# A change to a kernel

A Trainium2 kernel in raw Bass. Each change is traced through the code before it is run; then its result is given, and at the end why.

## The inputs

From the reference program:

~~~python
kernel_name = 'mk_recurrent_d1_jaxref_r8_f52d35'
~~~

The reference program's inputs, by name, type and shape:

~~~text
L0_attn_hidden_states: float32 [2, 1024, 512]
L0_attn_in_proj_w: float32 [512, 2048]
L0_attn_conv_w: float32 [1024, 4]
L0_attn_conv_b: float32 [1024]
L0_attn_x_proj_w: float32 [64, 1024]
L0_attn_dt_proj_w: float32 [1024, 32]
L0_attn_dt_bias: float32 [1024]
L0_attn_A_log: float32 [1024, 16]
L0_attn_D_param: float32 [1024]
L0_attn_out_proj_w: float32 [512, 1024]
L0_attn_dt_ln_w: float32 [32]
L0_attn_B_ln_w: float32 [16]
L0_attn_C_ln_w: float32 [16]
L0_ffn_gate_q: int32 [1376, 512]
L0_ffn_gate_scale: float32 [1376]
L0_ffn_gate_A: float32 [512, 32]
L0_ffn_gate_B: float32 [32, 1376]
L0_ffn_up_q: int32 [1376, 512]
L0_ffn_up_scale: float32 [1376]
L0_ffn_up_A: float32 [512, 32]
L0_ffn_up_B: float32 [32, 1376]
L0_ffn_down_q: int32 [512, 1376]
L0_ffn_down_scale: float32 [512]
L0_ffn_down_A: float32 [1376, 32]
L0_ffn_down_B: float32 [32, 512]
~~~

## The kernel

This version passes the check below. Parts that the changes do not touch are left out, as marked.

~~~python
from contextlib import ExitStack
import numpy as np
import concourse.bass as bass
from concourse import mybir
F32 = mybir.dt.float32
I32 = mybir.dt.int32
ALU = mybir.AluOpType
ACT = mybir.ActivationFunctionType
AX = mybir.AxisListType
P = 128
NB, L, H = 2, 1024, 512
D, NS, R, KC = 1024, 16, 32, 4
E = R + 2 * NS
I = 1376
IT = 11
IM = 126
HK, DB, TB = H // P, D // P, L // P
HALVES, DH = 2, DB // 2
CH = L // HALVES
JD = CH // P
LN_EPS, RMS_EPS = 1e-5, 1e-6
Q_ZERO, Q_STEP, LR_SCALE = 7.5, 0.005, 0.02
CW, CB, DTB, DP, AL = 0, KC, KC + 1, KC + 2, KC + 3
NCC = AL + NS
W_HALF = IT + DH
W_USES = DB + HALVES * W_HALF
FILL = 3
LATE = IT - FILL
STEPS = [("z", i, s) for i in range(DH) for s in range(2 * HK)] + [("d", j, s) for j in range(CH // P)
                                                                  for s in range(IT)]
QUARTERS = 4 * (NS - LATE)
REST = 6
def steps_of(p, h):
    steps = STEPS if h else STEPS[:-REST]
    return steps[len(steps) * p // QUARTERS:len(steps) * (p + 1) // QUARTERS]
def ends(p, h):
    done = []
    for kind, i, s in steps_of(p, h):
        if kind == "z" and s % HK == HK - 1:
            done.append(("z", i, s // HK))
        if kind == "d" and s == IT - 1:
            done.append(("d", i, 0))
    return done
SP_LATE = [("B", 9), ("Z", 0), ("B", 10), ("Z", 1), ("B", 11), ("z", 0, 0), ("Z", 2), ("z", 0, 1),
           ("B", 12), ("z", 1, 0), ("Z", 3), ("z", 1, 1), ("z", 2, 0), ("B", 13), ("z", 2, 1), ("z", 3, 0),
           ("B", 14), ("z", 3, 1), ("G", 0), ("w",), ("B", 15), ("d", 0, 0), ("d", 1, 0), ("W",), ("back",), ("G", 1),
           ("d", 2, 0), ("d", 3, 0)]
T_ACT = TB + 2
T_DVE = HALVES * NS * TB
YA = 6
YG = 3
YD = TB - YA
Y_ORDER = [2, 0, 3, 4, 5, 1, 6, 7]
def y_order(n):
    return list(range(TB)) if n == NS - 1 else Y_ORDER
def y_pos(n, tb):
    return y_order(n).index(tb)
TD_HALF = (NS - 1) * YD + TB
TC_HALF = (NS - 1) * YA
SCRATCH = 2048
LR_USES = 3 * IT
QD = 3
def prepared(m):
    return range(IT * m // (DB - 1), IT * (m + 1) // (DB - 1)) if m + 1 < DB else range(0)
A_USES = DB
M_HALF = 2 * IT + 2 * DH + JD
TH_TURNS = [DH // 2 + JD // 2, DH // 2 + JD // 2 - 1, DH // 2, DH // 2, 1]
M_USES = HALVES * M_HALF + TB
def build(nc, x, w_in, chan, w_x, w_dt, ln_w, w_out, gu_q, gu_s, dn_q, dn_s, lr_a, lr_b, out):
    ctx = ExitStack()
    with ctx:
        def sb(name, shape, dt=F32):
            return ctx.enter_context(nc.sbuf_tensor(name, shape, dt))
        def sem(name):
            return ctx.enter_context(nc.semaphore(name))
        w_gu = nc.dram_tensor("w_gu_scratch", [IT, P, 2 * HK * IM], F32).ap()
        ss_rows = nc.dram_tensor("ss_rows_scratch", [NB, E, L], F32).ap()
        z_rows = nc.dram_tensor("z_scratch", [NB, DB, P, L], F32).ap()
        g_rows = nc.dram_tensor("g_scratch", [NB, L, H], F32).ap()
        xnT = sb("xnT", [P, HK, L])
        xc = sb("xc", [P, DB, L])
# ... lines 82 to 86 left out
        bn = sb("bn", [P, 2, L])
# ... lines 88 to 90 left out
        w_ts = sb("w_ts", [P, 2, 2 * CH])
# ... lines 92 to 102 left out
        tmp = hb
# ... lines 104 to 116 left out
        WT = 2 * HK * IM
        wf = hid_flat[:, 0:QD * WT].rearrange("p (t c) -> p t c", t=QD)
        qs = [a[:, t, 0:WT].bitcast(I32) for a in (ub, bn) for t in range(2)]
        la = hid_flat[0:3 * R, QD * WT:QD * WT + IT * IM]
        lb = dtx_flat[0:3 * R, 0:IT * IM]
        scales = dt_flat[:, 0:2 * IT * IM + H]
        w_is = w_ts[:, :, 0:HK * P].rearrange("p t (k j) -> p t k j", k=HK)
        hc = cc[:, :, CW:CB + 1]
        negA = cc[:, :, AL:AL + NS]
        dt_slot = (DB + W_HALF + 1) % 2
        ssT1 = [w_ts[c * R:(c + 1) * R, dt_slot, 0:CH] for c in range(HALVES)]
        wdt1 = [w_ts[c * R:(c + 1) * R, dt_slot, CH:CH + DH * P] for c in range(HALVES)]
        yc_pairs = [yc[:, g, 0:2, :].rearrange("p a c -> p (a c)") for g in range(2)]
        psA = ctx.enter_context(nc.psum_tensor("psA", [P, 2, L], F32))
        psT = ctx.enter_context(nc.psum_tensor("psT", [P, 2, 512], F32))
        psM = ctx.enter_context(nc.psum_tensor("psM", [P, 2, 512], F32))
        s_past = sem("s_past")
        s_const = sem("s_const")
        s_fc = sem("s_fc")
        s_ident = sem("s_ident")
        s_negA = sem("s_negA")
        s_prep = sem("s_prep")
# ... lines 139 to 160 left out
        s_wp = sem("s_wp")
# ... lines 162 to 189 left out
        s_B = [sem("s_B0"), sem("s_B1")]
        s_u = sem("s_u")
        s_a = sem("s_a")
        s_scan = sem("s_scan")
        s_fg = sem("s_fg")
        s_fd = sem("s_fd")
        s_th = sem("s_th")
        s_ths = [sem(f"s_ths{t}") for t in range(5)]
        s_yb = sem("s_yb")
        s_ybr = sem("s_ybr")
        s_zl = sem("s_zl")
        s_y = sem("s_y")
        s_wo = sem("s_wo")
        s_xg = sem("s_xg")
        s_gl = sem("s_gl")
        s_sp = sem("s_sp")
        s_o = sem("s_o")
        s_out = sem("s_out")
        CREDITS = {
            "vector": [(s_af, 2), (s_mf, 2), (s_deq, QD), (s_lrr, 3), (s_xc, 2), (s_scan, 2),
                       (s_y, 1), (s_ybr, 1)],
# ... lines 211 to 215 left out
        def t_use(b, j):
            return b * T_ACT + j
        def t_group(b, h, n, tb):
            return b * T_DVE + h * (NS * TB) + n * TB + tb
        def summed(b, h, n, tb):
            at = n * YD + tb if n < NS - 1 else (NS - 1) * YD + y_pos(n, tb)
            return (b * HALVES + h) * TD_HALF + at
        def by_dve(n, tb):
            return n == NS - 1 or tb < YD
        def ring(n, e):
            return (2 * n + e) % 3
        def copied(b, h, n, tb):
            return (b * HALVES + h) * TC_HALF + n * YA + tb - YD
        def gathered(b, h, n):
            return 16 * ((b * HALVES + h) * (NS - 2) + n)
        def a_use(b, j):
            return b * A_USES + j
        def w_use(b, off):
            return b * W_USES + off
        def landed(b, off):
            return b * (8 * W_USES) + 16 * (off // 2 + 1)
        def w_half(h, n):
            return DB + h * W_HALF + n
        def m_half(b, h, j):
            return b * M_USES + h * M_HALF + j
        def unit(b, h, n, i):
            return b * (HALVES * NS * DH) + h * NS * DH + n * DH + i
        def fg_use(b, h, n):
            return b * (HALVES * W_HALF) + h * W_HALF + n
        def m_late(b, h, kind, i, c):
            return m_half(b, h, 2 * IT + (2 * i + c if kind == "z" else 2 * DH + i))
        def th_done(b, h, kind, i, c):
            return (b * HALVES + h) * (IT + 2 * DH + JD) + IT + (2 * i + c if kind == "z" else 2 * DH + i) + 1
        def th_slot(h, kind, i, c):
            if kind == "d":
                return i % 2 if i + 1 < JD else 4
            if i % 2 == 0:
                return c
            off = w_half(h, IT + i)
            return 2 + (off + c) % 2
        def th_turn(kind, i):
            if kind == "d" and i + 1 == JD:
                return 0
            return i // 2 if kind == "z" else DH // 2 + i // 2
        def th_stored(b, h, t, n):
            return 16 * ((b * HALVES + h) * TH_TURNS[t] + n + 2)
        def soft_tmp(h, i):
            late = yc_pairs if h else [hb[:, DH, :], hb[:, DH + 3, :]]
            return dtx[:, i, :], ([ub[:, 0, :], ub[:, 1, :]] + late)[i]
        def log_tile(h, i):
            return psA[:, i, :] if i < 2 else soft_tmp(h, i)[1]
        def blk(b, h, i):
            return b * DB + h * DH + i
        def lr_bank(part):
            return psM[:, 1, :] if part == 0 else psT[:, part - 1, :]
        def b_loads(b, h, pair):
            return b * (16 * HALVES * NS // 2) + (16 * (h * NS // 2 + 1)) + pair * 16
        def give_credits(engine, name):
            for s, n in CREDITS[name]:
                engine.sem_inc(s, n)
        def after_wait(engine):
            engine.sem_inc(s_past, 1)
        block = ctx.enter_context(nc.Block())
        @block.sync
        def _(sp):
            give_credits(sp, "sync")
            def load_x(b):
                for c in range(HALVES):
                    sp.dma_start(yT[:, c * JD:(c + 1) * JD, :],
                                 x[b, c * CH:(c + 1) * CH, :].rearrange("(a p) h -> p a h", p=P)).then_inc(s_x[c], 16)
            def load_small():
                sp.dma_start(wx, w_x).then_inc(s_wx, 16)
                for c in range(HALVES):
                    sp.dma_start(wdt[c], w_dt[:, 0:DH * P]).then_inc(s_wdt, 16)
            def load_w_in(b, m):
                sp.wait_ge(s_wp, w_use(b, m) + 1)
                sp.dma_start(w_is[:, m % 2, :, :], w_in[m]).then_inc(s_w[m % 2], 16)
            def load_q(turn):
                t = turn % QD
                sp.wait_ge(s_deq, turn + 1)
                if turn % 2 == 0:
                    sp.dma_start(qs[t], gu_q[turn // 2]).then_inc(s_q[t], 16)
                else:
                    sp.dma_start(qs[t][0:IM, 0:H], dn_q[turn // 2]).then_inc(s_q[t], 16)
# ... lines 300 to 312 left out
            for b in range(NB):
# ... lines 314 to 320 left out
                def load_g(n, off, t):
                    sp.wait_ge(s_wp, w_use(b, off) + 1)
                    sp.dma_start(w_ts[:, t, 0:WT], w_gu[n]).then_inc(s_w[t], 16)
                if b == 0:
                    for t in range(QD):
                        sp.wait_ge(s_wst[t], 16 + 16 * len(range(t, IT, QD)))
                for t in range(2):
                    load_g(t, w_half(0, t), t)
                sp.wait_ge(s_bc, b + 1)
                sp.dma_start(ss_rows[b, R:R + NS, :], ssB).then_inc(s_bst, 16)
                sp.wait_ge(s_tact, t_use(b, TB + 2) + 2)
                for c in range(HALVES):
                    sp.dma_start(ss_rows[b, 0:R, c * CH:(c + 1) * CH], ssT[c]).then_inc(s_bst, 16)
                sp.wait_ge(s_bst, 48 * b + 48)
                after_wait(sp)
                for h in range(HALVES):
                    def load_b(n, t):
                        sp.wait_ge(s_u, unit(b, h, n, 0) + 4)
                        sp.dma_start(bn[:, t, :], ss_rows[b, bass.ds(n + R, 1), :].to_broadcast([P, L])).then_inc(s_B[t], 16)
                    def load_z(i):
                        off = w_half(h, IT + i)
                        sp.wait_ge(s_wp, w_use(b, off) + 1)
                        sp.dma_start(w_is[:, off % 2, :, :], w_in[DB + h * DH + i]).then_inc(s_w[off % 2], 16)
                    def store(kind, i, c):
                        t = th_slot(h, kind, i, c)
                        sp.wait_ge(s_mf, m_late(b, h, kind, i, c) + 3)
                        if kind == "z":
                            place = z_rows[b, h * DH + i, :, c * CH:(c + 1) * CH]
                        else:
                            place = g_rows[b, (h * JD + i) * P:(h * JD + i + 1) * P, :]
                        sp.dma_start(place, th_tiles[t]).then_inc(s_ths[t], 16)
                    load_b(0, 0)
                    for n in range(2, FILL):
                        load_g(n, w_half(h, n), w_half(h, n) % 2)
                    with sp.Fori(0, LATE // 2) as g:
                        for t in range(2):
                            load_g(2 * g + (FILL + t), 2 * g + (w_half(h, FILL) + t), (w_half(h, FILL) + t) % 2)
                            load_b(2 * g + (1 + t), 1 - t)
                    for what in SP_LATE:
                        if what[0] == "B":
                            load_b(what[1], what[1] % 2)
                        elif what[0] == "Z":
                            load_z(what[1])
                        elif what[0] == "G":
                            if h + 1 < HALVES:
                                t = 2 + w_half(h + 1, what[1]) % 2
                                sp.wait_ge(s_ths[t], th_stored(b, h, t, DH // 2 - 1))
                                if what[1]:
                                    sp.wait_ge(s_dtp, blk(b, h + 1, DH))
                                load_g(what[1], w_half(h + 1, what[1]), w_half(h + 1, what[1]) % 2)
                        elif what[0] == "back":
                            sp.wait_ge(s_tfd, t_group(b, h, NS - 1, 0))
                            sp.wait_ge(s_yacc[0], gathered(b, h, NS - 2))
                            for t in range(4):
                                sp.wait_ge(s_ths[t], th_stored(b, h, t, DH // 2 - 1))
                            for i in range(DH):
                                sp.dma_start(hb[:, i, :], z_rows[b, h * DH + i]).then_inc(s_zl, 16)
                        elif what[0] == "w":
                            if h + 1 < HALVES:
                                sp.wait_ge(s_wp, w_use(b, w_half(h + 1, 1)) + 1)
                                sp.wait_ge(s_ths[2 + dt_slot], th_stored(b, h, 2 + dt_slot, DH // 2 - 1))
                                for c in range(HALVES):
                                    sp.dma_start(ssT1[c], ss_rows[b, 0:R, c * CH:(c + 1) * CH]).then_inc(s_wdt, 16)
                                    sp.dma_start(wdt1[c], w_dt[:, DH * P:]).then_inc(s_wdt, 16)
                        elif what[0] == "W":
                            if h + 1 == HALVES:
                                sp.wait_ge(s_a, unit(b, HALVES, 0, 0))
                                sp.wait_ge(s_yacc[0], gathered(b, h, NS - 2))
                                sp.dma_start(w_o, w_out).then_inc(s_wo, 16)
                        else:
                            store(*what)
                sp.wait_ge(s_u, unit(b, HALVES, 0, 0) + 8)
                for t in (0, 1, 4):
                    sp.wait_ge(s_ths[t], th_stored(b, HALVES - 1, t, TH_TURNS[t] - 1))
                sp.dma_start(gt, g_rows[b].rearrange("(a p) h -> p a h", p=P)).then_inc(s_gl, 16)
                sp.wait_ge(s_fd, b * TB + TB)
                sp.dma_start(xt, x[b].rearrange("(a p) h -> p a h", p=P)).then_inc(s_xg, 16)
                if b + 1 < NB:
                    sp.wait_ge(s_tfd, t_group(b, HALVES, 0, 0))
                    load_small()
                    sp.wait_ge(s_yb, blk(b, HALVES, 0))
                    load_x(b + 1)
                    load_w_in(b + 1, 0)
                    load_w_in(b + 1, 1)
                with sp.Fori(0, TB) as tb:
                    sp.wait_ge(s_o, b * TB + tb + 1)
                    sp.dma_start(out[b, bass.ts(tb, P), :], xt[:, tb, :]).then_inc(s_out, 16)
            sp.wait_ge(s_out, NB * TB * 16 + 16)
        @block.gpsimd
        def _(pool):
            give_credits(pool, "gpsimd")
            pool.memset(ident[:, :], 0.0).then_inc(s_ident, 1)
# ... lines 413 to 415 left out
            def layer_norm(b):
                for tb in range(TB):
                    if tb % JD == 0:
                        pool.wait_ge(s_nm, HALVES * b + tb // JD + 1)
                        after_wait(pool)
                    pool.tensor_scalar(yT[:, tb, :], yT[:, tb, :], rs[:, tb:tb + 1], nm[:, tb:tb + 1],
                                       ALU.mult, ALU.add).then_inc(s_xn, 1)
            layer_norm(0)
            for b in range(NB):
                for h in range(HALVES):
                    def input(n, t, i):
                        pool.wait_ge(s_scan, unit(b, h, n, i) + 1)
                        pool.tensor_tensor(ub[:, i % 2, :], dtx[:, i, :], bn[:, t, :], ALU.mult).then_inc(s_u, 1)
                    if h == 0:
                        for i in range(DH):
# ... lines 431 to 433 left out
                            pool.tensor_scalar(w, e, 1.0, None, ALU.add).then_inc(s_e1, 1)
                    pool.wait_ge(s_B[0], b_loads(b, h, 0))
                    for i in range(DH):
                        pool.wait_ge(s_dtx, blk(b, h, i) + 1)
                        input(0, 0, i)
                    def gather_y(n, e):
                        pool.wait_ge(s_tcp, copied(b, h, n, YD + e * YG + YG))
                        pool.wait_ge(s_yacc[e], gathered(b, h, n - 1))
                        pool.dma_start(yT[:, YD + e * YG:YD + e * YG + YG, :].rearrange("p a c -> p (a c)"),
                                       yc[:, ring(n, e), :, :].rearrange("p a c -> p (a c)"),
                                       accum_op=ALU.add).then_inc(s_yacc[e], 16)
# ... lines 445 to 455 left out
                def add_x(tb):
                    pool.wait_ge(s_mf, m_half(b, HALVES, 0) + tb + 3)
                    pool.tensor_tensor(xt[:, tb, :], xt[:, tb, :], gt[:, tb, :], ALU.add).then_inc(s_o, 1)
# ... lines 459 to 463 left out
        def _(act):
            give_credits(act, "scalar")
            def layer_norm(b):
                for c in range(HALVES):
                    half = slice(c * JD, (c + 1) * JD)
                    act.wait_ge(s_mv, b * TB + (c + 1) * JD)
                    act.activation(rs[:, half], mv[:, half, 1], ACT.Sqrt, bias=LN_EPS).then_inc(s_std, 1)
                for tb in range(TB):
                    act.wait_ge(s_tfa, t_use(b, tb) + 1)
                    act.activation(xnT[:, :, tb * P:(tb + 1) * P],
                                   psT[:, tb % 2, :].rearrange("p (k t) -> p k t", k=HK),
                                   ACT.Copy).then_inc(s_tact, 1)
# ... lines 476 to 478 left out
            for b in range(NB):
                def start_conv(m):
                    act.wait_ge(s_wp, w_use(b, m) + 3)
                    act.wait_ge(s_xc, b * DB + m + 1)
                    act.activation(tmp[:, m % 2, :], psA[:, m % 2, :], ACT.Identity,
                                   bias=hc[:, m, KC:KC + 1], scale=hc[:, m, KC - 1:KC]).then_inc(s_acc, 1)
# ... lines 485 to 509 left out
                for h in range(HALVES):
# ... lines 511 to 523 left out
                    def exp_abs(h, i):
                        k = blk(b, h, i)
                        e, w = soft_tmp(h, i)
                        act.wait_ge(s_abs, k + 1)
                        act.activation(e, e, ACT.Exp, scale=-1.0).then_inc(s_e, 1)
                    def one_plus_exp(h, i):
                        k = blk(b, h, i)
                        e, w = soft_tmp(h, i)
                        exp_abs(h, i)
                        act.wait_ge(s_e, k + 1)
                        if i > 1:
                            act.wait_ge(s_yacc[3 - i], gathered(b, h - 1, NS - 5 + i))
                        act.activation(w, e, ACT.Identity, bias=1.0).then_inc(s_e1, 1)
                    def log(h, i):
                        k = blk(b, h, i)
                        act.wait_ge(s_e1, k + 1)
                        if i > 1:
                            act.wait_ge(s_nd, k + 1)
                        act.activation(log_tile(h, i), soft_tmp(h, i)[1], ACT.Ln).then_inc(s_ln, 1)
                    def decay(n, i):
                        act.wait_ge(s_scan, unit(b, h, n, i) + 1)
                        act.activation(psA[:, i % 2, :], dt[:, i, :], ACT.Exp,
                                       scale=negA[:, h * DH + i, bass.ds(n, 1)]).then_inc(s_a, 1)
                    def tanh_gate(n, t):
                        act.wait_ge(s_fg, fg_use(b, h, n) + 1)
                        act.activation(th[0:IM, t, :], psM[0:IM, 0, :], ACT.Tanh, scale=0.5).then_inc(s_th, 1)
                    def scale_y(n, tb):
# ... lines 551 to 555 left out
                        else:
                            e, a = divmod(tb - YD, YG)
                            if 2 * n + e == 3 and a == 0:
                                act.wait_ge(s_ths[4], th_stored(b, h, 4, -1))
                            if 2 * n + e > 4:
                                act.wait_ge(s_yacc[1 - e], gathered(b, h, (2 * n + e - 3) // 2))
                            to = yc[:, ring(n, e), a, :]
                        act.activation(to, psT[:, y_pos(n, tb) % 2, :], ACT.Copy,
                                       scale=ssm[:, tb, R + NS + n:R + NS + n + 1]).then_inc(s_tcp, 1)
                    def ahead(n):
                        tanh_gate(n, n % 2)
                    def tanh_late(h, kind, i, c):
                        t, bank = th_slot(h, kind, i, c), c if kind == "z" else i % 2
                        if kind == "d":
                            act.wait_ge(s_fd, b * TB + h * JD + i + 1)
                        elif c == 0:
                            act.wait_ge(s_fg, fg_use(b, h, IT + i) + 1)
                        else:
                            act.wait_ge(s_wp, w_use(b, w_half(h, IT + i)) + 3)
                        if kind == "z" and i == 0:
                            n = IT - 1 - (IT - 1 - c) % 2
                            act.wait_ge(s_mf, m_half(b, h, 2 * n + 1) + 3)
                        else:
                            act.wait_ge(s_ths[t], th_stored(b, h, t, th_turn(kind, i) - 1))
                            if t == 4:
                                act.wait_ge(s_yacc[1], gathered(b, h, NS - 3))
                        act.activation(th_tiles[t], psM[:, bank, :], ACT.Tanh, scale=0.5).then_inc(s_th, 1)
                    if h == 0:
                        for t in range(2):
                            act.wait_ge(s_ths[t], th_stored(b, h, t, -1))
                        for i in range(2):
                            relu_abs(0, i)
                        for i in range(2):
                            exp_abs(0, i)
                        for i in range(2, DH):
                            relu_abs(0, i)
                            exp_abs(0, i)
                        ahead(0)
                    act.wait_ge(s_dtr, blk(b, h, DH))
                    for i in range(DH):
                        log(h, i)
                    if h:
                        tanh_late(h - 1, "d", JD - 1, 0)
                        for t in range(2):
                            act.wait_ge(s_ths[t], th_stored(b, h, t, -1))
                        ahead(0)
                    for i in range(DH):
                        act.wait_ge(s_dt, blk(b, h, i) + 1)
                        decay(0, i)
                        if i == 1:
                            ahead(1)
                    ahead(2)
                    decay(1, 0)
                    for n in range(LATE):
                        for i in range(DH):
                            decay(n + 1 + (i + 1) // DH, (i + 1) % DH)
                            if i == 2:
                                tanh_gate(n + FILL, (n + FILL) % 2)
                            for tb in Y_ORDER[2 * i:2 * i + 2]:
# ... lines 615 to 636 left out
        def _(pe):
            give_credits(pe, "tensor")
            def layer_norm(b, tb):
                pe.wait_ge(s_xn, b * TB + tb + 1)
                pe.wait_ge(s_tact, t_use(b, tb) + 1)
                for k in range(HK):
                    mm = pe.transpose(psT[:, tb % 2, k * P:(k + 1) * P], yT[:, tb, k * P:(k + 1) * P], ident[:, :])
                mm.then_inc(s_tfa, 1)
            def in_proj(t, dst, c):
                for k in range(HK):
                    mm = pe.matmul(psA[:, dst, c * 512:(c + 1) * 512], w_is[:, t, k, :],
                                   xnT[:, k, c * 512:(c + 1) * 512], start=(k == 0), stop=(k == HK - 1))
                return mm
            def low_rank(j):
                pe.wait_ge(s_lrr, 3 * j + 3)
                at = slice(j * IM, (j + 1) * IM)
                for k in range(HK):
                    for gu in range(2):
                        rows = slice(gu * R, (gu + 1) * R)
                        mm = pe.matmul(lr_bank(gu)[:, k * IM:(k + 1) * IM], la[rows, k * P:(k + 1) * P],
                                       lb[rows, at], start=True, stop=True)
                        if k == HK - 1:
                            mm.then_inc(s_lr, 1)
                rows = slice(2 * R, 3 * R)
                pe.matmul(lr_bank(2)[0:IM, :], la[rows, at], lb[rows, 0:H], start=True, stop=True).then_inc(s_lr, 1)
            def gate_up(b, h, n, t, q, land):
                gu = q // 2
                if q == 0:
                    pe.wait_ge(s_w[t], land)
                if q % 2 == 0:
                    pe.wait_ge(s_mf, m_half(b, h, 2 * n + gu) + 1)
                for k in range(2 * (q % 2), 2 * (q % 2) + 2):
                    at = (gu * HK + k) * IM
                    mm = pe.matmul(psM[0:IM, gu, :], w_ts[:, t, at:at + IM],
                                   xnT[:, k, h * CH:(h + 1) * CH], start=(k == 0), stop=(k == HK - 1))
                if q % 2 == 1:
                    mm.then_inc(s_fg if gu == 0 else s_wp, 1)
# ... lines 674 to 676 left out
            for b in range(NB):
                def x_part(m):
                    pe.wait_ge(s_w[m % 2], landed(b, m))
                    pe.wait_ge(s_af, a_use(b, m) + 1)
                    for c in range(HALVES):
                        if m == 0:
                            pe.wait_ge(s_tact, t_use(b, (c + 1) * JD) + 2)
                        mm = in_proj(m % 2, m % 2, c)
                    mm.then_inc(s_wp, 1)
                def x_proj(k):
                    pe.wait_ge(s_xc, b * DB + k + 3)
                    for c in range(2):
                        mm = pe.matmul(psM[c * E:(c + 1) * E, 0, :], wx[:, k, :], xc[:, k, c * CH:(c + 1) * CH],
                                       start=(k == 0), stop=(k == DB - 1))
                    return mm
# ... lines 692 to 723 left out
                def turn_b_rows():
                    pe.wait_ge(s_sn, 2 * b + 2)
                    for a in range(TB):
                        mm = pe.transpose(psT[0:NS, a // JD, a % JD * P:(a % JD + 1) * P], ssm[:, a, R:R + NS],
                                          ident[:, :])
                    mm.then_inc(s_bt, 1)
                for h in range(HALVES + 1):
# ... lines 731 to 743 left out
                    def turn_back(i):
                        pe.wait_ge(s_tdve, summed(b, h, 0, 0))
                        pe.wait_ge(s_ybr, blk(b, h - 1, i) + 1)
                        for tb in range(TB):
                            mm = pe.transpose(psT[:, tb // 4, tb % 4 * P:(tb % 4 + 1) * P],
                                              yT[:, tb, i * P:(i + 1) * P], ident[:, :])
                        mm.then_inc(s_yb, 1)
# ... lines 751 to 767 left out
                    def z_part(i, step):
                        off = w_half(h, IT + i)
                        c, k = divmod(step, HK)
                        if step == 0:
                            pe.wait_ge(s_w[off % 2], landed(b, off))
                        if k == 0:
                            pe.wait_ge(s_mf, m_late(b, h, "z", i, c) + 1)
                        mm = pe.matmul(psM[:, c, :], w_is[:, off % 2, k, :], xnT[:, k, c * 512:(c + 1) * 512],
                                       start=(k == 0), stop=(k == HK - 1))
                        if k == HK - 1:
                            mm.then_inc(s_fg if c == 0 else s_wp, 1)
                    def down(h, j, k):
                        if k == 0:
                            pe.wait_ge(s_mf, m_late(b, h, "d", j, 0) + 1)
                        if k == IT - 1 and j == 0:
                            pe.wait_ge(s_mf, m_half(b, h, 2 * IT - 1) + 3)
                        mm = pe.matmul(psM[:, j % 2, :], hid[0:IM, k, j * P:(j + 1) * P], w_dn[0:IM, k, :],
                                       start=(k == 0), stop=(k == IT - 1))
                        if k == IT - 1:
                            mm.then_inc(s_fd, 1)
                    if h == HALVES:
                        break
                    def ahead(n):
                        for q in range(4):
                            gate_up(b, h, n, w_half(h, n) % 2, q, landed(b, w_half(h, n)))
                    if h == 0:
                        dt_proj(0, 0)
                        dt_proj(0, 1)
                        turn_b_rows()
                        for i in range(2, DH):
                            dt_proj(0, i)
                        for q in range(1, 4):
                            gate_up(b, 0, 0, 0, q, landed(b, w_half(0, 0)))
                        pe.wait_ge(s_bc, b + 1)
                    else:
                        turn_back(0)
                        for kind, j, k in STEPS[-REST:]:
                            down(h - 1, j, k)
                        for i in range(1, DH):
                            turn_back(i)
                            gate_up(b, h, 0, w_half(h, 0) % 2, i - 1, landed(b, w_half(h, 0)))
                        gate_up(b, h, 0, w_half(h, 0) % 2, DH - 1, landed(b, w_half(h, 0)))
                    for n in range(1, FILL):
                        ahead(n)
                    for n in range(LATE):
                        for q in range(4):
                            turn(n, n % 2, Y_ORDER[2 * q])
                            turn(n, n % 2, Y_ORDER[2 * q + 1])
                            gate_up(b, h, n + FILL, w_half(h, n + FILL) % 2, q, landed(b, w_half(h, n + FILL)))
                    for p in range(QUARTERS):
                        n, q = LATE + p // 4, p % 4
# ... lines 819 to 829 left out
                def out_part(tb, ks):
                    if ks[0] == 0:
                        pe.wait_ge(s_mf, m_half(b, HALVES, 0) + tb + 1)
                    for k in ks:
                        if tb == 0:
                            pe.wait_ge(s_y, b * DB + k + 2)
                        mm = pe.matmul(psM[:, tb % 2, :], xc[:, k, tb * P:(tb + 1) * P], w_o[:, k, :],
                                       start=(k == 0), stop=(k == DB - 1))
                    if ks[-1] == DB - 1:
                        mm.then_inc(s_sp, 1)
# ... lines 840 to 846 left out
                if b + 1 < NB:
                    pe.wait_ge(s_ybr, blk(b, HALVES, 0) + 1)
                for tb in range(2, TB):
                    out_part(tb, range(DB))
# ... lines 851 to 854 left out
        def _(dve):
            give_credits(dve, "vector")
            def stt(out, in0, scalar, in1, op0, op1):
                return dve.scalar_tensor_tensor(out=out, in0=in0, scalar=scalar, in1=in1, op0=op0, op1=op1)
            psT_row = psT[:, :, :].rearrange("p a c -> p (a c)")
            def statistics(b, c):
                dve.wait_ge(s_x[c], 16 * b + 16)
                for tb in range(c * JD, (c + 1) * JD):
                    dve.bn_stats(st[:, tb, :], yT[:, tb, :]).then_inc(s_st, 1)
                for tb in range(c * JD, (c + 1) * JD):
                    dve.wait_ge(s_st, b * TB + tb + 1)
                    dve.bn_aggr(mv[:, tb, :], st[:, tb, :]).then_inc(s_mv, 1)
            def scale_shift(b, c):
                k, half = HALVES * b + c, slice(c * JD, (c + 1) * JD)
                dve.wait_ge(s_std, k + 1)
                dve.reciprocal(rs[:, half], rs[:, half]).then_inc(s_rstd, 1)
                dve.wait_ge(s_rstd, k + 1)
                stt(nm[:, half], mv[:, half, 0], -1.0, rs[:, half], ALU.mult, ALU.mult).then_inc(s_nm, 1)
# ... lines 873 to 887 left out
            def add_low_rank(j):
                dve.wait_ge(s_deq, 2 * j + 2 + QD)
                for gu in range(2):
                    w = wf[:, j % QD, gu * HK * IM:(gu + 1) * HK * IM]
                    dve.wait_ge(s_lr, 3 * j + gu + 1)
                    stt(w, lr_bank(gu)[:, 0:HK * IM], LR_SCALE, w, ALU.mult, ALU.add).then_inc(s_lrr, 1)
                w = w_dn[0:IM, j, :]
                dve.wait_ge(s_lr, 3 * j + 3)
                stt(w, lr_bank(2)[0:IM, :], LR_SCALE, w, ALU.mult, ALU.add).then_inc(s_lrr, 1)
# ... lines 897 to 905 left out
            for b in range(NB):
                def conv(m, t):
                    dve.wait_ge(s_acc, b * DB + m + 1)
                    for k in range(KC - 2, -1, -1):
                        lag = KC - 1 - k
                        if k < KC - 2:
                            dve.wait_ge(s_tap, b * (2 * DB) + 2 * m + lag - 1)
                        ins = stt(tmp[:, t, lag:L], psA[:, t, 0:L - lag], hc[:, m, k:k + 1], tmp[:, t, lag:L],
                                  ALU.mult, ALU.add)
                        ins.then_inc(s_tap if k else s_af, 1)
# ... lines 916 to 926 left out
                dve.tensor_tensor(ssm[:, :, :].rearrange("p (c a) e -> p c a e", c=2),
                                  psT[:, 0, :].rearrange("p (a c e) -> p c a e", c=2, e=E),
                                  lnw[:, :].rearrange("p (c a e) -> p c a e", c=1, a=1).to_broadcast([P, 2, JD, E]),
                                  ALU.mult).then_inc(s_xpr, 1)
                dve.wait_ge(s_rms, 2 * b + 2)
                dve.reciprocal(ms[:, :, :], ms[:, :, :]).then_inc(s_rinv, 1)
                dve.wait_ge(s_rinv, b + 1)
                dve.wait_ge(s_xpr, b + 1)
                dve.tensor_tensor(twice.rearrange("p a (c r) -> p a c r", c=HALVES),
                                  ssm[:, :, 0:R].rearrange("p a (c r) -> p a c r", c=1).to_broadcast([P, TB, HALVES, R]),
                                  ms[:, :, 0:1].rearrange("p a (c r) -> p a c r", c=1).to_broadcast([P, TB, HALVES, R]),
                                  ALU.mult).then_inc(s_sn1, 1)
                for g, (lo, hi) in enumerate([(R, R + NS), (R + NS, E)]):
                    dve.tensor_tensor(ssm[:, :, lo:hi], ssm[:, :, lo:hi],
                                      ms[:, :, g + 1:g + 2].to_broadcast([P, TB, hi - lo]), ALU.mult).then_inc(s_sn, 1)
                for h in range(HALVES + 1):
                    def lost(h, i):
                        k = blk(b, h, i)
                        e, w = soft_tmp(h, i)
                        dve.wait_ge(s_e1, k + 1)
                        stt(e, w, -1.0, e, ALU.add, ALU.subtract).then_inc(s_nd, 1)
                        dve.wait_ge(s_nd, k + 1)
                        dve.wait_ge(s_dtr, k + 1)
                        dve.tensor_tensor(dt[:, i, :], dt[:, i, :], e, ALU.subtract).then_inc(s_rl, 1)
                    def relu(i):
                        k = blk(b, 0, i)
                        dve.wait_ge(s_abs, k + 1)
                        dve.tensor_scalar(dt[:, i, :], psA[:, i % 2, :], cc[:, i, DTB:DTB + 1], 0.0,
                                          ALU.add, ALU.max).then_inc(s_dtr, 1)
                    def drive(i):
                        k = blk(b, h, i)
                        dve.wait_ge(s_rl, k + 1)
                        dve.wait_ge(s_ln, k + 1)
                        dve.tensor_tensor(dt[:, i, :], log_tile(h, i), dt[:, i, :], ALU.add).then_inc(s_dt, 1)
                        dve.wait_ge(s_dt, k + 1)
                        dve.tensor_tensor(dtx[:, i, :], dt[:, i, :], xc[:, h * DH + i, :], ALU.mult).then_inc(s_dtx, 1)
                    def finish_y(i):
                        k, m = blk(b, h - 1, i), (h - 1) * DH + i
                        dve.wait_ge(s_yb, k + 1)
                        stt(xc[:, m, :], xc[:, m, :], cc[:, m, DP:DP + 1], psT_row, ALU.mult, ALU.add).then_inc(s_ybr, 1)
                        dve.wait_ge(s_zl, 16 * blk(b, h, 0))
                        dve.wait_ge(s_ybr, k + 2)
                        stt(xc[:, m, :], xc[:, m, :], 0.5, tmp[:, i, :], ALU.mult, ALU.mult).then_inc(s_y, 1)
                    def scan(n, t, i):
                        dve.wait_ge(s_a, unit(b, h, n, i) + 1)
                        dve.wait_ge(s_u, unit(b, h, n, i) + 9)
                        if i == 0 and n > 1:
                            dve.wait_ge(s_tfd, t_group(b, h, n - 1, 0))
                        dve.tensor_tensor_scan(hb[:, t * DH + i, :], psA[:, i % 2, :], ub[:, i % 2, :], 0.0,
                                               ALU.mult, ALU.add).then_inc(s_scan, 1)
                    def add_y(n, tb):
                        at = y_pos(n, tb)
                        dve.wait_ge(s_tfd, t_group(b, h, n, at) + 1)
                        if n > 0:
# ... lines 981 to 984 left out
                            stt(yT[:, tb, :], psT[:, at % 2, :], ssm[:, tb, R + NS + n:R + NS + n + 1], yT[:, tb, :],
                                ALU.mult, ALU.add).then_inc(s_tdve, 1)
                        else:
                            dve.tensor_scalar(yT[:, tb, :], psT[:, at % 2, :], ssm[:, tb, R + NS:R + NS + 1], None,
                                              ALU.mult).then_inc(s_tdve, 1)
                    def silu_gate(n, t):
                        dve.wait_ge(s_th, (b * HALVES + h) * (IT + 2 * DH + JD) + n + 1)
                        stt(th[0:IM, t, :], th[0:IM, t, :], 1.0, psM[0:IM, 0, :], ALU.add, ALU.mult).then_inc(s_mf, 1)
                    def hidden(n, t):
                        dve.wait_ge(s_wp, w_use(b, n + w_half(h, 0)) + 3)
                        dve.wait_ge(s_mf, m_half(b, h, 2 * n) + 3)
                        stt(hid[0:IM, n, :], th[0:IM, t, :], 0.5, psM[0:IM, 1, :], ALU.mult, ALU.mult).then_inc(s_mf, 1)
                    def silu_late(h, kind, i, c):
                        t, bank = th_slot(h, kind, i, c), c if kind == "z" else i % 2
                        dve.wait_ge(s_th, th_done(b, h, kind, i, c))
                        stt(th_tiles[t], th_tiles[t], 1.0, psM[:, bank, :], ALU.add, ALU.mult).then_inc(s_mf, 1)
                    def slot(n):
                        for i in range(DH):
                            scan(n + 1, 1 - n % 2, i)
                            for tb in Y_ORDER[2 * i:2 * i + 2]:
                                if by_dve(n, tb):
                                    add_y(n, tb)
                            if i == DH - 1:
                                silu_gate(n + FILL, (n + FILL) % 2)
                            if i == 0:
                                hidden(n + FILL - 1, (n + FILL - 1) % 2)
# ... lines 1011 to 1032 left out
                        drive(3)
                        scan(0, 0, 2)
                        hidden(1, 1)
                        scan(0, 0, 3)
                        silu_gate(2, 0)
                    else:
                        finish_y(0)
                        lost(1, 3)
                        finish_y(1)
                        finish_y(2)
                        silu_late(0, "d", JD - 1, 0)
                        finish_y(3)
                        drive(0)
                        silu_gate(0, 0)
                        drive(1)
                        scan(0, 0, 0)
                        hidden(0, 0)
                        drive(2)
                        scan(0, 0, 1)
                        silu_gate(1, 1)
                        drive(3)
                        scan(0, 0, 2)
                        hidden(1, 1)
                        scan(0, 0, 3)
                        silu_gate(2, 0)
                    if h == 0:
                        dve.wait_ge(s_tfa, t_use(b, TB))
                    else:
                        dve.wait_ge(s_yb, blk(b, h, 0))
                    for n in range(LATE):
                        slot(n)
                    for p in range(QUARTERS):
                        n, q = LATE + p // 4, p % 4
# ... lines 1066 to 1069 left out
                        if p:
                            for what in ends(p - 1, h):
                                silu_late(h, *what)
                        if by_dve(n, y_order(n)[2 * q + 1]):
                            add_y(n, y_order(n)[2 * q + 1])
                        if p == 0:
                            hidden(IT - 1, (IT - 1) % 2)
                        if h + 1 < HALVES and n == NS - 1 and q > 0:
                            lost(h + 1, q - 1)
                    for what in ends(QUARTERS - 1, h):
                        silu_late(h, *what)
                dve.wait_ge(s_gl, 16 * b + 16)
                for tb in range(TB):
                    dve.wait_ge(s_sp, b * TB + tb + 1)
                    stt(gt[:, tb, :], psM[:, tb % 2, :], 0.5, gt[:, tb, :], ALU.mult, ALU.mult).then_inc(s_mf, 1)
                    if b + 1 < NB and tb == 2:
                        for c in range(HALVES):
                            statistics(b + 1, c)
                    if b + 1 < NB and tb == 3:
                        for c in range(HALVES):
                            scale_shift(b + 1, c)
def kernel(**inputs):
    import concourse.bacc as bacc
    from concourse.bass_utils import run_bass_kernel_spmd
    def arr(name):
        return np.asarray(inputs[name])
    def pad(a, axis):
        width = [(0, 0)] * a.ndim
        width[axis] = (0, IT * IM - I)
        return np.pad(a, width)
    def wide(a):
        return np.pad(a, ((0, 0), (0, IT * IM - a.shape[1])))
    def per_channel(a):
        return a.reshape(DB, P, -1).transpose(1, 0, 2)
    def ffn_in(q):
        return pad(q, 0).reshape(IT, IM, HK, P).transpose(0, 3, 2, 1)
    A, F = "L0_attn_", "L0_ffn_"
# ... lines 1107 to 1124 left out
    args = [nc.dram_tensor(n, a.shape, mybir.dt.from_np(a.dtype), kind="ExternalInput").ap() for n, a in data.items()]
    args.append(nc.dram_tensor("out_dram", (NB, L, H), F32, kind="ExternalOutput").ap())
# ... lines 1127 to 1130 left out
~~~

## The check

Each version is built for the chip and then run in the instruction-level simulator with its race detector on. The run must end, and the outputs must be finite and agree with the reference within bounds. A version can fail by a data race, a semaphore race, a deadlock, NaN or inf, wrong values, a read of memory that it has not written, or a refusal by the build. The simulator fills memory that was never written with NaN and refuses most reads of bytes that still belong to an earlier tile.

## Change 1, to the kernel above

~~~diff
--- before.py
+++ after.py
@@ -43,7 +43,7 @@
     return done
 SP_LATE = [("B", 9), ("Z", 0), ("B", 10), ("Z", 1), ("B", 11), ("z", 0, 0), ("Z", 2), ("z", 0, 1),
            ("B", 12), ("z", 1, 0), ("Z", 3), ("z", 1, 1), ("z", 2, 0), ("B", 13), ("z", 2, 1), ("z", 3, 0),
-           ("B", 14), ("z", 3, 1), ("G", 0), ("w",), ("B", 15), ("d", 0, 0), ("d", 1, 0), ("W",), ("back",), ("G", 1),
+           ("B", 14), ("z", 3, 1), ("G", 0), ("w",), ("B", 15), ("d", 0, 0), ("d", 1, 0), ("b",), ("W",), ("back",), ("G", 1),
            ("d", 2, 0), ("d", 3, 0)]
 T_ACT = TB + 2
 T_DVE = HALVES * NS * TB
@@ -126,6 +126,7 @@
         dt_slot = (DB + W_HALF + 1) % 2
         ssT1 = [w_ts[c * R:(c + 1) * R, dt_slot, 0:CH] for c in range(HALVES)]
         wdt1 = [w_ts[c * R:(c + 1) * R, dt_slot, CH:CH + DH * P] for c in range(HALVES)]
+        z_first = [w_ts[:, 0, :], w_ts[:, 1, :], bn[:, 0, :], bn[:, 1, :]]
         yc_pairs = [yc[:, g, 0:2, :].rearrange("p a c -> p (a c)") for g in range(2)]
         psA = ctx.enter_context(nc.psum_tensor("psA", [P, 2, L], F32))
         psT = ctx.enter_context(nc.psum_tensor("psT", [P, 2, 512], F32))
@@ -198,6 +199,8 @@
         s_yb = sem("s_yb")
         s_ybr = sem("s_ybr")
         s_zl = sem("s_zl")
+        s_zw = sem("s_zw")
+        s_zb = sem("s_zb")
         s_y = sem("s_y")
         s_wo = sem("s_wo")
         s_xg = sem("s_xg")
@@ -369,6 +372,8 @@
                                     sp.wait_ge(s_dtp, blk(b, h + 1, DH))
                                 load_g(what[1], w_half(h + 1, what[1]), w_half(h + 1, what[1]) % 2)
                         elif what[0] == "back":
+                            if h + 1 < HALVES:
+                                continue
                             sp.wait_ge(s_tfd, t_group(b, h, NS - 1, 0))
                             sp.wait_ge(s_yacc[0], gathered(b, h, NS - 2))
                             for t in range(4):
@@ -382,6 +387,16 @@
                                 for c in range(HALVES):
                                     sp.dma_start(ssT1[c], ss_rows[b, 0:R, c * CH:(c + 1) * CH]).then_inc(s_wdt, 16)
                                     sp.dma_start(wdt1[c], w_dt[:, DH * P:]).then_inc(s_wdt, 16)
+                            else:
+                                for t in range(2):
+                                    sp.wait_ge(s_wp, w_use(b + 1, t) + 1)
+                                    sp.wait_ge(s_ths[2 + t], th_stored(b, h, 2 + t, DH // 2 - 1))
+                                    sp.dma_start(z_first[t], z_rows[b, t]).then_inc(s_zw, 16)
+                        elif what[0] == "b":
+                            if h + 1 == HALVES:
+                                for t in range(2):
+                                    sp.wait_ge(s_u, unit(b, HALVES, 0, 0) + 4 + 4 * t)
+                                    sp.dma_start(z_first[2 + t], z_rows[b, 2 + t]).then_inc(s_zb, 16)
                         elif what[0] == "W":
                             if h + 1 == HALVES:
                                 sp.wait_ge(s_a, unit(b, HALVES, 0, 0))
@@ -400,6 +415,7 @@
                     load_small()
                     sp.wait_ge(s_yb, blk(b, HALVES, 0))
                     load_x(b + 1)
+                    sp.wait_ge(s_y, blk(b, 1, 0) + 1)
                     load_w_in(b + 1, 0)
                     load_w_in(b + 1, 1)
                 with sp.Fori(0, TB) as tb:
@@ -594,15 +610,15 @@
                     act.wait_ge(s_dtr, blk(b, h, DH))
                     for i in range(DH):
                         log(h, i)
-                    if h:
-                        tanh_late(h - 1, "d", JD - 1, 0)
-                        for t in range(2):
-                            act.wait_ge(s_ths[t], th_stored(b, h, t, -1))
-                        ahead(0)
                     for i in range(DH):
                         act.wait_ge(s_dt, blk(b, h, i) + 1)
                         decay(0, i)
-                        if i == 1:
+                        if i == 1 and h:
+                            tanh_late(h - 1, "d", JD - 1, 0)
+                            for t in range(2):
+                                act.wait_ge(s_ths[t], th_stored(b, h, t, -1))
+                            ahead(0)
+                        if i == 1 + h:
                             ahead(1)
                     ahead(2)
                     decay(1, 0)
@@ -800,13 +816,11 @@
                             gate_up(b, 0, 0, 0, q, landed(b, w_half(0, 0)))
                         pe.wait_ge(s_bc, b + 1)
                     else:
-                        turn_back(0)
-                        for kind, j, k in STEPS[-REST:]:
-                            down(h - 1, j, k)
-                        for i in range(1, DH):
+                        for i in range(DH):
                             turn_back(i)
-                            gate_up(b, h, 0, w_half(h, 0) % 2, i - 1, landed(b, w_half(h, 0)))
-                        gate_up(b, h, 0, w_half(h, 0) % 2, DH - 1, landed(b, w_half(h, 0)))
+                            for kind, j, k in STEPS[len(STEPS) - REST:][2 * i:2 * i + 2]:
+                                down(h - 1, j, k)
+                        ahead(0)
                     for n in range(1, FILL):
                         ahead(n)
                     for n in range(LATE):
@@ -964,9 +978,18 @@
                         k, m = blk(b, h - 1, i), (h - 1) * DH + i
                         dve.wait_ge(s_yb, k + 1)
                         stt(xc[:, m, :], xc[:, m, :], cc[:, m, DP:DP + 1], psT_row, ALU.mult, ALU.add).then_inc(s_ybr, 1)
-                        dve.wait_ge(s_zl, 16 * blk(b, h, 0))
+                        if h == HALVES:
+                            dve.wait_ge(s_zl, 16 * DH * (b + 1))
+                            gate_y(k, m, tmp[:, i, :])
+                    def gate_y(k, m, z):
                         dve.wait_ge(s_ybr, k + 2)
-                        stt(xc[:, m, :], xc[:, m, :], 0.5, tmp[:, i, :], ALU.mult, ALU.mult).then_inc(s_y, 1)
+                        stt(xc[:, m, :], xc[:, m, :], 0.5, z, ALU.mult, ALU.mult).then_inc(s_y, 1)
+                    def gate_first(i):
+                        if i < 2:
+                            dve.wait_ge(s_zw, 32 * b + 32)
+                        else:
+                            dve.wait_ge(s_zb, 32 * b + 32)
+                        gate_y(blk(b, 0, i), i, z_first[i])
                     def scan(n, t, i):
                         dve.wait_ge(s_a, unit(b, h, n, i) + 1)
                         dve.wait_ge(s_u, unit(b, h, n, i) + 9)
@@ -1039,21 +1062,21 @@
                         finish_y(0)
                         lost(1, 3)
                         finish_y(1)
+                        drive(0)
                         finish_y(2)
+                        drive(1)
+                        finish_y(3)
+                        scan(0, 0, 0)
                         silu_late(0, "d", JD - 1, 0)
-                        finish_y(3)
-                        drive(0)
+                        drive(2)
                         silu_gate(0, 0)
-                        drive(1)
-                        scan(0, 0, 0)
+                        scan(0, 0, 1)
                         hidden(0, 0)
-                        drive(2)
-                        scan(0, 0, 1)
-                        silu_gate(1, 1)
                         drive(3)
                         scan(0, 0, 2)
+                        silu_gate(1, 1)
+                        scan(0, 0, 3)
                         hidden(1, 1)
-                        scan(0, 0, 3)
                         silu_gate(2, 0)
                     if h == 0:
                         dve.wait_ge(s_tfa, t_use(b, TB))
@@ -1076,6 +1099,8 @@
                             hidden(IT - 1, (IT - 1) % 2)
                         if h + 1 < HALVES and n == NS - 1 and q > 0:
                             lost(h + 1, q - 1)
+                        if h + 1 == HALVES and n == NS - 1:
+                            gate_first(q)
                     for what in ends(QUARTERS - 1, h):
                         silu_late(h, *what)
                 dve.wait_ge(s_gl, 16 * b + 16)
~~~

### Trace

1. Hunks in order.
 - `SP_LATE` gains `("b",)` between `("d", 1, 0)` and `("W",)`.
 - `z_first`: four [128, 1024] views on `w_ts` slots 0 and 1 and `bn` slots 0 and 1.
 - New semaphores `s_zw` and `s_zb`.
 - SP "back" is skipped for h=0.
 - SP "w" at h=1 loads `z_rows[b, 0..1]` into `w_ts`; "b" at h=1 loads `z_rows[b, 2..3]` into `bn`.
 - SP waits on `s_y` before `load_w_in(b + 1, 0)`.
 - ACT, h=1: the last `tanh_late` and `ahead(0)` move after `decay(0, 1)`; `ahead(1)` moves after `decay(0, 2)`.
 - PE, h=1: `turn_back` is interleaved with the six remaining `down` steps, then `ahead(0)`.
 - DVE: `finish_y` at h=1 only does the D-term; `gate_y` and `gate_first` are added; the start of h=1 is reordered; `gate_first(q)` runs at n=15 of h=1.

2. Constants: DH=4, JD=4, IT=11, W_HALF=15, QUARTERS=32. `STEPS` has 32 z steps and 44 d steps. The last six are d j=3, s=5..10. `[2 * i:2 * i + 2]` gives pairs for i=0,1,2 and an empty list for i=3, so PE runs every step once and in order. `down` at j=3, k≥5 has no wait, so PE needs only `s_ybr` between the `turn_back` calls. `finish_y(i)` supplies that on DVE in the order 0,1,2,3. PE's side closes.

3. Shapes of `z_first`: `w_ts` is [P, 2, 2*CH] = [128, 2, 1024] and `bn` is [128, 2, 1024], matching `z_rows[b, t]`, [128, 1024]. All are F32 in SBUF. `gate_y` is defined after `finish_y` in the same scope but before any call, so the name resolves.

4. Are the h=0 z rows in DRAM before SP reads them at h=1, with the waits of "back" gone at h=0? Slots 2 and 3 are waited for by "G" at h=0 with `th_stored(b, h, t, DH // 2 - 1)`. For slots 0 and 1, ACT waits `s_ths[t]` with `th_stored(b, 1, t, -1)` before `ahead(0)`. SP's own h=1 store `("z", 0, 0)` waits on `s_mf` values that descend from it, and it precedes "w" in `SP_LATE`. The chain orders stores before loads.

5. `s_zl` count: now 4 DMAs of 16 per batch, all at h=1. The wait is `16 * DH * (b + 1)` = 64, then 128. It is reached only by the full set. `s_zw` and `s_zb` each get 32 per batch, and the waits are 32 and 64. These agree.

6. `s_y` order: `gate_first` 0..3, then `finish_y` 0..3 at h=2. With its credit of 1, `out_part`'s `b * DB + k + 2` means k+1 gates done. SP's `blk(b, 1, 0) + 1` = 8b+5 means four gates done, so `w_ts` may be rewritten. This closes.

7. Scan over `hb` without the removed load: `scan(0, 0, i)` at h=1 writes `hb[0..3]`, last read by PE for n=14. DVE has already waited in `add_y(15, ..)` for `s_tfd` values beyond those groups, and matmuls complete in program order as the Trainium skill's TensorE page says. Ordered.

8. Now the DVE order at h=1: `finish_y(0)`, `lost(1, 3)`, `finish_y(1)`, `drive(0)`, `finish_y(2)`, `drive(1)`, `finish_y(3)`, `scan(0, 0, 0)`, `silu_late(0, "d", JD - 1, 0)`, `drive(2)`, and so on. ACT first: `log` 0..3 need `s_nd` from `lost(1, 2)` and `lost(1, 3)`, both earlier. `decay(0, 0)` needs `s_dt` from `drive(0)`, and `decay(0, 1)` that of `drive(1)`. Both are issued before DVE's scan, so ACT reaches `tanh_late(h - 1, "d", JD - 1, 0)` without help from the scan.

9. What does `scan(0, 0, 0)` itself wait for? `s_a` from `decay(0, 0)` is available. The other wait is `dve.wait_ge(s_u, unit(b, h, n, i) + 9)`. At b=0, h=1, unit = 64, so the value is 73. The offset fits eight initial credits: `load_b` waits `unit + 4`, which must pass at n=0 and n=1 for both `bn` slots to be first filled. Thus 65 inputs must be done, the 65th being Pool's first `input` of h=1.

10. Pool at h=1 executes `pool.wait_ge(s_B[0], b_loads(b, h, 0))`. For b=0: 16*(1*16//2 + 1) = 16*9 = 144. Increments to `s_B[0]` during h=0 come from even n: `load_b(0, 0)`, n=2,4,6,8 from the `Fori`, and 10,12,14 from `SP_LATE`. That is 8 loads, 128. The h=0 value of 16 is exactly one load, so no credit is present in the formula. The ninth load is `load_b(0, 0)` at the head of SP's h=1 loop.

11. Can SP reach that load? SP's program for h=0 ends with the `SP_LATE` items `("G", 1)`, `("d", 2, 0)`, `("d", 3, 0)`. The last calls `store("d", 3, 0)`, which executes `sp.wait_ge(s_mf, m_late(b, h, kind, i, c) + 3)`. M_HALF is 22+8+4 = 34. `m_late(0, 0, "d", 3, 0)` = 22+8+3 = 33, so the wait is 36. `s_mf` has 2 credits from vector, so 34 increments are needed. Increment number 34 is the one of `silu_late(0, "d", 3, 0)`.

12. Is that `silu_late` issued anywhere earlier? For h=0 `steps_of` uses `STEPS[:-REST]`, which drops d j=3, s=5..10. `ends` therefore never yields `("d", 3, 0)` at h=0. The only issue is the line at h=1, which the diff puts after `scan(0, 0, 0)`. Before the change it stood after `finish_y(2)`, ahead of every scan.

13. Closing the loop:
 - DVE at `scan(0, 0, 0)` waits for Pool's `input(0, 0, 0)`.
 - Pool waits for `s_B[0]` ≥ 144.
 - SP must issue `load_b(0, 0)` for h=1, and is stopped at `store("d", 3, 0)`.
 - That store waits for `silu_late(0, "d", 3, 0)`, which is behind the scan on DVE's in-order stream.

 No other engine raises `s_mf` or issues the B load in the printed lines. The cycle depends on no timing.

14. Remaining places, briefly. The "w" loads at h=1 wait `w_use(b + 1, t) + 1`, so the `w_ts` slots are past their last z matmuls. The "b" loads wait for `s_u` 132 and 136 at b=0, meaning the `bn` slots' last inputs are done. Both come in h=1's late part, after the stall. The omitted lines of `add_y`, `turn` and `scale_y` decide nothing in the cycle.

15. Weighing: the added z loads look ordered and the counts agree. The reordered DVE prologue, however, puts a scan that needs the B row of h=1 before the activation whose store SP must perform before loading that row. This occurs on the first batch, on every schedule, and no earlier fault was found. The forecast is a hang.

Verdict before the run: it deadlocks (chance of passing: 3 in 100).

### Result

The version deadlocked.

~~~text
DeadlockException: Deadlock detected!
simulate(): machine quiescent with 23 timeline(s) still parked — deadlock:
  Core 0: SP waits for DVE, DVE waits for PL, PL waits for SP.
  The program has branches, so an instruction said to be still to come may never run.
  Core 0: SP is stuck at I-262 (DMACopy, kernel.py:354): s_M_free (Sem132) is 35 and must be >= 36. DVE I-8995 (TensorScalarPtr, kernel.py:872) would add 1, but comes 1 instruction after I-8993, where DVE is stuck; 118 more instructions would add to it.
  Core 0: DVE is stuck at I-8993 (TensorScalarPtr, kernel.py:998): s_u (Sem166) is 72 and must be >= 73. PL I-1012 (TensorTensor, kernel.py:444) would add 1, but comes 1 instruction after I-1011, where PL is stuck; 191 more instructions would add to it.
  Core 0: PL is stuck at I-1011 (EventSemaphore, just before kernel.py:444): s_B0 (Sem164) is 128 and must be >= 144. SP I-264 (DMACopy, kernel.
~~~

## Trying a fix

Step 13 found this cycle. `s_M_free` 35 below 36 is SP's `store("d", 3, 0)`, `s_u` 72 below 73 is `scan(0, 0, 0)`, `s_B0` 128 below 144 is Pool; the message is cut there. Issuing the `silu_late` before that scan breaks it.

~~~diff
--- before.py
+++ after.py
@@ -1067,6 +1067,6 @@
                         drive(1)
                         finish_y(3)
+                        silu_late(0, "d", JD - 1, 0)
                         scan(0, 0, 0)
-                        silu_late(0, "d", JD - 1, 0)
                         drive(2)
                         silu_gate(0, 0)
~~~

`silu_late` needs ACT's `tanh_late`, which now follows two decays. They need `drive(0)` and `drive(1)`, both earlier on DVE, and with two `s_scan` credits no scan of this half. PE's six `down` steps need only the `finish_y` calls. SP can then store and load the B row. The z loads and `gate_first`, never reached before, could hide a race or an alias in left-out lines; their printed waits and counts close. Chance of passing: 85 in 100.

The patched version passed the check.

The run confirms that this order ends and agrees within bounds in the simulator; the patched version was not run on a chip. The patch cures the fault. It gives up the overlap of `scan(0, 0, 0)` with the wait for the last `tanh_late`; the rest of the change stays. The forecast's "need only the `finish_y` calls" is too narrow: `turn_back` also runs `pe.wait_ge(s_tdve, summed(b, h, 0, 0))`.

## Why change 1 failed

Each engine runs its own stream in order, so a wait whose increment stands behind it through other engines cannot be met. The code and the message show this. Before the change that `silu_late` preceded every scan of h=1, which protected these lines. The Trainium skill's hang-debugging page names unsatisfiable semaphore waits as a usual cause, so a chip should hang too (not run).

The trace in hindsight. Steps 8 to 13 decided it, with steps 9 to 11 giving the three counts, and they hold.

Steps 4, 6, 7 and 14 judge the new z loads and the scan's reuse of `hb`. The failing run stopped before the z loads and settled nothing about them; the patched version keeps those lines and passes in the simulator. Step 7 leans on the partly omitted `add_y`, and step 14's dismissal of omitted lines could not be checked from the print; for the cycle the message bears it out, since its three stuck waits all stand in printed lines.

To carry over. When one engine's instructions are reordered, follow each wait that now stands ahead of an increment through the other engines to the queue that feeds it, and check that this queue is not stopped earlier, at a wait that needs the increment now behind.
